# A change to a kernel

A Trainium2 kernel in raw Bass. Each change is traced through the code before it is run; then its result is given, and at the end why.

## The inputs

From the reference program:

~~~python
kernel_name = 'mk_prb_d1_jaxref_r4_a9d5df'
~~~

The reference program's inputs, by name, type and shape:

~~~text
L0_attn_x: float32 [8, 512, 256]
L0_attn_ln1_g: float32 [256]
L0_attn_ln1_b: float32 [256]
L0_attn_ln2_g: float32 [256]
L0_attn_ln2_b: float32 [256]
L0_attn_att_time_mix: float32 [1, 1, 256]
L0_attn_att_combined_mix: float32 [1, 1, 256]
L0_attn_time_decay: float32 [256]
L0_attn_time_first: float32 [256]
L0_attn_Wk: float32 [256, 256]
L0_attn_Wv: float32 [256, 256]
L0_attn_Wr: float32 [256, 256]
L0_attn_Wo: float32 [256, 256]
L0_attn_ffn_time_mix: float32 [1, 1, 256]
L0_attn_ffn_combined_mix: float32 [1, 1, 256]
L0_attn_Fk: float32 [1024, 256]
L0_attn_Fv: float32 [256, 1024]
L0_attn_Fr: float32 [256, 256]
L0_ffn_norm_weight: float32 [256]
L0_ffn_router_weight: float32 [16, 256]
L0_ffn_router_bias: float32 [16]
L0_ffn_fc1_weight: float32 [16, 1024, 256]
L0_ffn_fc1_bias: float32 [16, 1024]
L0_ffn_fc2_weight: float32 [16, 256, 1024]
L0_ffn_fc2_bias: float32 [16, 256]
~~~

## The kernel

This version passes the check below. Parts that the changes do not touch are left out, as marked.

~~~python
import numpy as np
import concourse.bass as bass
from concourse import mybir
from contextlib import ExitStack
F32, F32R, BF16, I32 = mybir.dt.float32, mybir.dt.float32r, mybir.dt.bfloat16, mybir.dt.int32
U32 = mybir.dt.uint32
ALU, ACT, AX = mybir.AluOpType, mybir.ActivationFunctionType, mybir.AxisListType
P = 128
NSEQ, T, C = 8, 512, 256
N = NSEQ * T
CC = C // P
TT = T // P
NT = N // P
H = 4 * C
HF = H // P
E, F, CAP = 16, 1024, N // 16
FF = F // P
HALVES = CAP // P
SEG = P // E
ROW = C + E
# ... lines 21 to 24 left out
DVE_PASS = 39
(LN1_G, LN1_B, LN2_G, LN2_B, TM1, CM1, TM2, CM2, DECAY, FIRST, NORM_W) = range(11)
# ... lines 27 to 32 left out
def build(nc, x, params, w_proj, w_fk, w_fv, router_w, router_b, fc1, fc1_b, fc2, fc2_b, const, bits_i, bits_f, out):
    rows = nc.dram_tensor("token_rows", (N, ROW), F32).ap()
# ... lines 35 to 37 left out
    with ctx:
        def sb(name, shape, dt=F32):
            return ctx.enter_context(nc.sbuf_tensor(name, shape, dt))
        def sem(name):
            return ctx.enter_context(nc.semaphore(name))
        prm = sb("prm", [P, 11, CC])
# ... lines 44 to 47 left out
        shift1 = sb("shift1", [P, CC])
        shift2 = sb("shift2", [P, CC])
# ... lines 50 to 61 left out
        idx = sb("idx", [P, 2 * E], U32)
        stat = sb("stat", [P, 10, NT])
        st = sb("st", [P, NT, 6])
        st2 = sb("st2", [P, TT, 6])
# ... lines 66 to 87 stand in the diff
            at[0] += n
            assert at[0] <= ARENA, at[0]
            return arena[:, at[0] - n:at[0]]
# ... lines 91 to 97 stand in the diff
        xres, obuf = (take(TT * C).rearrange("p (j c) -> p j c", j=TT) for _ in range(2))
        z2 = x4T.rearrange("p c t -> p (c t)").rearrange("p (j c) -> p j c", j=TT)
        at[0] = 0
        xall = take(NT * C)
# ... lines 102 to 108 stand in the diff
        lt, ex, pt, pm, mt = (take(NT * E) for _ in range(5))
        ph_i, pl_i = (take(NT * E).bitcast(I32) for _ in range(2))
        ph, pl = (take(NT * E // 2).bitcast(BF16) for _ in range(2))
# ... lines 112 to 118 stand in the diff
        idf = take(32).rearrange("p (g k) -> p g k", g=2)
        idr = take(P)[0:2 * E]
        at[0] = 0
        w1 = [zT[:, 0:2048].rearrange("p (c f) -> p c f", c=CC), zT[:, 4096:6144].rearrange("p (c f) -> p c f", c=CC)]
# ... lines 123 to 141 stand in the diff
        z_ready, zT_psum, zT_ready = sem("z_ready"), sem("zT_psum"), sem("zT_ready")
        lg_psum, lg_ready = sem("lg_psum"), sem("lg_ready")
        z_stored = [sem("z_stored0"), sem("z_stored1")]
        lg_stored = [sem("lg_stored0"), sem("lg_stored1")]
        xsel_in = sem("xsel_in")
        x1_ready, u1_ready, xm1_ready, u1_used = sem("x1_ready"), sem("u1_ready"), sem("xm1_ready"), sem("u1_used")
        k_done, r_done, v_done = sem("k_done"), sem("r_done"), sem("v_done")
        ek_ready, th_ready, v_used, th_used = sem("ek_ready"), sem("th_ready"), sem("v_used"), sem("th_used")
# ... lines 150 to 157 stand in the diff
        xres_in, out_stored = sem("xres_in"), sem("out_stored")
        cnt_ready, total_done = sem("cnt_ready"), sem("total_done")
        tok_psum, exp_ready, gates_ready, gates_stored = (sem(n) for n in (
            "tok_psum", "exp_ready", "gates_ready", "gates_stored"))
        sub_ready = sem("sub_ready")
        tail_cnt, tail_psum, onehots_ready, ids_psum = (sem(n) for n in (
            "tail_cnt", "tail_psum", "onehots_ready", "ids_psum"))
# ... lines 165 to 174 stand in the diff
            nc.tensor.matmul(o, wh, xl, start=False, stop=False)
            return nc.tensor.matmul(o, wl, xh, start=False, stop=stop)
        class Chain:
            def __init__(self, eng, s, per_round=()):
                self.eng, self.s, self.base, self.n = eng, s, 0, 0
                self.per_round = list(per_round)
            def step(self, ins):
                self.n += 1
                return ins.then_inc(self.s, 1)
            def join(self, behind=0):
                self.eng.wait_ge(self.s, self.base + (self.n - behind))
            def link(self, ins):
                self.step(ins)
                self.join()
                return ins
            def begin(self):
                self.start, self.base, self.n = self.base + self.n, 0, 0
                self.per, self.i = self.per_round.pop(0), 0
            def round(self, i):
                assert self.i == 0 or self.n == self.per, (self.n, self.per)
                self.base, self.n, self.i = self.start + i * self.per, 0, 1
            def end(self, rounds):
                assert self.n == self.per, (self.n, self.per)
                self.base, self.n = self.start + rounds * self.per, 0
        def after(eng, signal, value):
            if not (isinstance(value, int) and value <= 0):
                eng.wait_ge(signal, value)
        def tell(eng, ins, signal, value):
            ins.then_inc(signal, 1)
            eng.wait_ge(signal, value)
# ... lines 205 to 212 left out
        def pairs(eng, chain, n, body):
            chain.begin()
            for k in range(2):
                chain.round(k)
                body(k, k, True)
            with eng.Fori(1, n // 2) as j:
                for k in range(2):
# ... lines 220 to 225 stand in the diff
            x_t = x.rearrange("(g t p) c -> g p t c", g=4, p=P)
            sp.dma_start(cst[:, :], const).then_inc(const_in, 16)
            sp.dma_start(prm[:, :, :], params).then_inc(const_in, 16)
            for g in range(4):
                sp.dma_start(xall[:, g * 2048:(g + 1) * 2048].rearrange("p (t c) -> p t c", c=C), x_t[g]).then_inc(x_in[g], 16)
            sp.dma_start(rw[:, :, :], router_w).then_inc(router_in, 16)
            sp.dma_start(rb[:, :], router_b).then_inc(router_in, 16)
            sp.dma_start(bit_i[:, :], bits_i).then_inc(router_in, 16)
# ... lines 234 to 240 stand in the diff
                    sp.wait_ge(z_ready, 2 * j + k + 1)
                    sp.dma_start(z_rows[bass.ds(2 * j + k, 1), :, :, 0:C].rearrange("b p j r -> (b p) j r"), zst[k]).then_inc(z_stored[k], 16)
                    sp.wait_ge(lg_ready, 2 * j + k + 1)
                    sp.dma_start(logit_rows[bass.ds(2 * j + k, 1), :, :].rearrange("b e t -> (b e) t"), lgs[k]).then_inc(lg_stored[k], 16)
            for k in range(2):
                sp.wait_ge(lg_stored[k], 16 * NSEQ // 2)
                sp.wait_ge(z_stored[k], 16 * NSEQ // 2)
# ... lines 248 to 252 left out
            with sp.Fori(0, NSEQ - 1) as b:
                sp.wait_ge(out_ready, b + 1)
                sp.dma_start(out_b[bass.ds(b, 1), :, :, :].rearrange("b p j c -> (b p) j c"), obuf).then_inc(out_stored, 16)
                sp.wait_ge(out_stored, 16 * (b + 1))
                sp.dma_start(xres, x_b[bass.ds(b + 1, 1), :, :, :].rearrange("b p j c -> (b p) j c")).then_inc(xres_in, 16)
# ... lines 258 to 266 stand in the diff
            for q in range(TT):
                sp.dma_start(gate_rows[:, q, :, C:ROW],
                             gates[:, q * SEG * E:(q + 1) * SEG * E].rearrange("p (s e) -> p s e", e=E)).then_inc(gates_stored, 16)
            sp.wait_ge(ids_ready, 1)
            ids_v = index_rows.rearrange("(g e) (h l) -> (e h) g l", g=2, l=16)
            for g in range(2):
                sp.dma_start(ids_v[:, g, :], idf[:, g, :]).then_inc(ids_stored, 16)
# ... lines 274 to 331 stand in the diff
            ch.link(A.activation(decay[:, :], decay[:, :], ACT.Exp, scale=-1.0))
            A.activation(first[:, :], prm[:, FIRST, :], ACT.Exp).then_inc(mixing_ready, 1)
            act.wait_ge(router_in, 64)
            def stage_a(b, k, early):
                pair = (K_, V_)[k]
                act.wait_ge(zT_psum, b + 1)
                A.activation(zT_c[:, :, bass.ds(b * T, T)], pair[:, :, :], ACT.Copy).then_inc(zT_ready, 1)
# ... lines 339 to 341 left out
                A.activation(lgs[k], R_[0:E, k, :], ACT.Identity, bias=rb[:, 0:1]).then_inc(lg_ready, 1)
            pairs(act, ch, NSEQ, stage_a)
            def mix_in(b, k):
                for c in range(CC):
                    ch.step(A.activation(x1p[k][:, c, 1:T + 1], zT_c[:, c, bass.ds(b * T, T)], ACT.Identity,
# ... lines 347 to 353 stand in the diff
                A.activation(ek, ek, ACT.Exp).then_inc(ek_ready, 1)
                act.wait_ge(r_done, b + 1)
                after(act, y_ready, b)
                A.activation(th, R_[:, :, :], ACT.Tanh, scale=0.5).then_inc(th_ready, 1)
            def ffn(b):
                act.wait_ge(fr_done, b + 1)
                A.activation(thf, R_[:, :, :], ACT.Tanh, scale=0.5).then_inc(thf_ready, 1)
# ... lines 361 to 372 stand in the diff
                for j in range(TT):
                    last = A.activation(z2[:, j, :], K_[:, j // 2, (j % 2) * C:(j % 2 + 1) * C], ACT.Identity,
                                        scale=sm[:, 5, j:j + 1], bias=sm[:, 6, j:j + 1])
                last.then_inc(z2_ready, 1)
                act.wait_ge(z2T_done, b + 1)
                after(act, x4_ready, b)
                for c in range(CC):
                    last = A.activation(x3p[:, c, 1:T + 1], V_[:, c, :], ACT.Identity,
                                        scale=prm[:, LN2_G, c:c + 1], bias=prm[:, LN2_B, c:c + 1])
                last.then_inc(x3_ready, 1)
# ... lines 383 to 389 stand in the diff
            attention(0)
            mix_in(1, 1)
            norm2(0)
            def one(b, k):
                attention(b)
                last_one = isinstance(b, int)
                if not last_one:
                    act.wait_ge(x2_ready, b)
                    act.wait_ge(xm1_ready, b + 1)
                    mix_in(b + 1, 1 - k)
                ffn(b - 1)
                norm2(b)
            passes(act, ch, one)
# ... lines 403 to 427 stand in the diff
            M = nc.tensor
            pe.wait_ge(const_in, 32)
            def stage_a(b, k, early):
                pair = (K_, V_)[k]
                pe.wait_ge(z_ready, b + 1)
                if not early:
                    pe.wait_ge(zT_ready, b - 1)
                for j in range(TT):
                    for c in range(CC):
                        last = M.transpose(pair[:, c, j * P:(j + 1) * P], zst[k][:, j, c * P:(c + 1) * P], ident)
                last.then_inc(zT_psum, 1)
# ... lines 439 to 443 left out
                for c in range(CC):
                    last = M.matmul(R_[0:E, k, :], rwn[:, c, :], zT_c[:, c, bass.ds(b * T, T)], start=(c == 0), stop=(c == CC - 1))
                last.then_inc(lg_psum, 1)
# ... lines 447 to 451 left out
            def project(w, out_pair, sig):
                for m in range(CC):
                    for c in range(CC):
                        o = slice(m * P, (m + 1) * P)
                        last = product3(out_pair[:, m, :], wproj_h[:, w, c, o], wproj_l[:, w, c, o],
                                        *(v[:, c, :] for v in ((y_h, y_l) if w == 3 else (xm2_h, xm2_l) if w == 4 else (xm1_h, xm1_l))),
                                        start=(c == 0), stop=(c == CC - 1))
                last.then_inc(sig, 1)
            def kvr(b):
                pe.wait_ge(xm1_ready, b + 1)
                after(pe, z2_ready, b)
                project(0, K_, k_done)
                project(2, R_, r_done)
# ... lines 465 to 474 stand in the diff
                    pe.wait_ge(th_ready, b + 2)
                project(4, R_, fr_done)
                for f in range(HF):
                    if f >= 2:
                        pe.wait_ge(relu_done, b * HF + f - 1)
                    elif search and f == 0:
                        pe.wait_ge(ek_ready, b + 2)
                    for c in range(CC):
                        o = slice(f * P, (f + 1) * P)
                        last = product3(K_[:, f % 2, :], wfk_h[:, c, o], wfk_l[:, c, o], xm2_h[:, c, :], xm2_l[:, c, :],
                                        start=(c == 0), stop=(c == CC - 1))
                    last.then_inc(fk_done, 1)
                    if search and f % 2 == 0:
                        step_total(b, f // 2)
                    if f >= 2:
                        hidden_out(b, f - 2)
# ... lines 491 to 497 stand in the diff
                    total().then_inc(total_done, 1)
            def attention_out(b):
                pe.wait_ge(y_ready, b + 1)
                project(3, V_, wo_done)
            def to_tokens(pair, src, sig):
                for j in range(TT):
                    for c in range(CC):
                        last = M.transpose(pair[:, j // 2, (j % 2) * C + c * P:(j % 2) * C + (c + 1) * P],
                                           src[:, c, j * P:(j + 1) * P], ident)
                last.then_inc(sig, 1)
            def x4_tokens(b):
                pe.wait_ge(x4_ready, b + 1)
                pe.wait_ge(thf_ready, b + 1)
                to_tokens(R_, x4T, x4tok)
            def norm2(b):
# ... lines 513 to 516 left out
                for c in range(CC):
                    for j in range(TT):
                        last = M.transpose(V_[:, c, j * P:(j + 1) * P], z2[:, j, c * P:(c + 1) * P], ident)
                last.then_inc(z2T_done, 1)
# ... lines 521 to 533 left out
            for q in range(TT):
                last = M.transpose(K_[:, 0, q * P:(q + 1) * P], xsel[:, q * P:(q + 1) * P], ident)
            last.then_inc(tok_psum, 1)
            pe.wait_ge(tail_cnt, 1)
            M.matmul(V_[:, 0, 0:2], cst[:, BLOCK:BLOCK + P], cnt[:, 0:2], start=True, stop=True)
            M.matmul(V_[:, 0, 4:6], cst[:, TRI:TRI + P], cnt[:, 0:2], start=True, stop=True).then_inc(tail_psum, 1)
            pe.wait_ge(tail_cnt, 2)
            M.matmul(V_[:, 0, 0:1], cst[:, TRI:TRI + P], cnt[:, 0:1], start=True, stop=True).then_inc(tail_psum, 1)
            pe.wait_ge(tail_cnt, 3)
            for q in range(TT):
                last = M.transpose(V_[:, 1, q * P:(q + 1) * P], pos[:, q * P:(q + 1) * P], ident)
            last.then_inc(tail_psum, 1)
            pe.wait_ge(onehots_ready, 1)
            for n in range(NT):
                for g in range(2):
                    lo, hi = (n * E + g * 8) * 16, (n * E + g * 8 + 8) * 16
                    last = M.matmul(O_[:, g, 0:256], onehot[:, lo:hi], place[:, 2 * lo:2 * hi], start=(n == 0), stop=(n == NT - 1))
# ... lines 551 to 592 stand in the diff
                dve.wait_ge(x_in[g], 16)
                for t in range(8 * g, 8 * g + 8):
                    ins = V.bn_stats(st[:, t, :], xall[:, t * C:(t + 1) * C])
            ch.link(ins)
            def moments(s, mean, dif, m2, var, tmp):
                ch.step(V.tensor_tensor(mean, s[:, :, 1], s[:, :, 4], ALU.add))
# ... lines 599 to 604 left out
            V.tensor_scalar(stat[:, 3, :], stat[:, 7, :], EPS, None, ALU.add).then_inc(var_ready, 1)
# ... lines 606 to 608 left out
            V.tensor_scalar(stat[:, 5, :], stat[:, 8, :], EPS, None, ALU.add).then_inc(var2_ready, 1)
# ... lines 610 to 614 left out
            for c in range(CC):
                ins = V.tensor_scalar(rwn[:, c, :], rw[:, c, :], prm[:, NORM_W, c:c + 1], None, ALU.mult)
            ins.then_inc(rwn_ready, 1)
# ... lines 618 to 620 left out
            def stage_a(b, k, early):
# ... lines 622 to 624 left out
                for j in range(TT):
                    t = b * TT + j
                    ins = V.tensor_scalar(zst[k][:, j, :], xall[:, bass.ds(t * C, C)], stat[:, 8, bass.ds(t, 1)],
                                          stat[:, 9, bass.ds(t, 1)], ALU.mult, ALU.add)
                ins.then_inc(z_ready, 1)
            pairs(dve, ch, NSEQ, stage_a)
            dve.wait_ge(proj_in, 16)
            ch.link(V.tensor_scalar(raw_proj[:, 3, :, :], raw_proj[:, 3, :, :], 0.5, None, ALU.mult))
            ch.link(V.tensor_copy(wproj_h[:, :, :, :], raw_proj))
            ch.step(V.tensor_tensor(wproj_l[:, :, :, :], raw_proj, wproj_h[:, :, :, :].bitcast(F32), ALU.subtract))
            dve.wait_ge(fk_in, 16)
# ... lines 636 to 642 stand in the diff
                dve.wait_ge(lg_stored[k], 8 * NSEQ)
            for v in (*x1p, x3p):
# ... lines 645 to 647 left out
            tell(dve, V.memset(bp[:, :, 0:1], 0.0), arena_b, 1)
            dve.wait_ge(xsel_in, 16)
            V.tensor_scalar(junk[:, :], xsel[:, :], 0.0, None, ALU.is_ge, ALU.add, accum_out=cnt[:, 0:1]).then_inc(cnt_ready, 1)
# ... lines 651 to 665 left out
            def mix(b, src, u, shift, cm, hi, lo, ready):
                ch.step(V.scalar_tensor_tensor(xm[:, 0, :], src[:, 0, 0:T], shift[:, 0:1], u[:, 0, :], ALU.mult, ALU.add))
                ch.link(V.scalar_tensor_tensor(xm[:, 1, :], src[:, 1, 0:T], shift[:, 1:2], u[:, 1, :], ALU.mult, ALU.add))
                ch.link(V.scalar_tensor_tensor(xm[:, 1, :], src[:, 1, 2:T + 2], prm[:, cm, 1:2], xm[:, 1, :], ALU.mult, ALU.add))
                ch.link(V.tensor_copy(hi[:, :, :], xm))
                tell(dve, V.tensor_tensor(lo[:, :, :], xm, hi[:, :, :].bitcast(F32), ALU.subtract), ready, b + 1)
            def wkv(b, search):
                dve.wait_ge(k_done, b + 1)
                V.tensor_scalar(ek, K_[:, :, :], K_CLAMP, None, ALU.min).then_inc(clamp_ready, 1)
# ... lines 675 to 704 left out
                after(dve, wo_done, b)
                ch.link(V.tensor_copy(y_h[:, :, :], kv))
                if search:
                    decide(b, 4)
# ... lines 709 to 717 stand in the diff
            def ffn_out(b):
                dve.wait_ge(x4tok, b + 1)
                dve.wait_ge(xres_in, 16 * b + 16)
                tell(dve, V.tensor_tensor(obuf.rearrange("p (a j) c -> p a (j c)", a=2), R_[:, :, :],
                                        xres.rearrange("p (a j) c -> p a (j c)", a=2), ALU.add), out_ready, b + 1)
# ... lines 723 to 725 left out
            def norm2(b):
                dve.wait_ge(x2tok, b + 1)
                after(dve, z2_ready, b)
                for j in range(TT):
                    ins = V.bn_stats(st2[:, j, :], K_[:, j // 2, (j % 2) * C:(j % 2 + 1) * C])
                ch.link(ins)
                moments(st2, sm[:, 0, :], sm[:, 1, :], sm[:, 2, :], sm[:, 3, :], sm[:, 7, :])
                V.tensor_scalar(sm[:, 4, :], sm[:, 3, :], EPS, None, ALU.add).then_inc(v2_ready, 1)
                dve.wait_ge(r2_ready, b + 1)
# ... lines 735 to 741 stand in the diff
            mix1(1, 1)
            residual1(0, 0)
# ... lines 744 to 761 left out
            dve.wait_ge(out_stored, 16 * NSEQ)
# ... lines 763 to 809 left out
            tell(dve, V.tensor_scalar(place_v[:, :, 0, :], place_v[:, :, 0, :], cst[:, PCOL:PCOL + 1], None, ALU.mult), onehots_ready, 1)
            dve.wait_ge(ids_psum, 1)
            for g in range(2):
                ch.link(V.tensor_tensor(diag, O_[:, g, 0:256].rearrange("p (e k) -> p e k", e=8),
                                        cst[:, DIAG:DIAG + 8].unsqueeze(2).to_broadcast([P, 8, 32]), ALU.mult))
                ch.link(V.tensor_reduce(ids[:, g, :], diag.rearrange("p e k -> p k e"), AX.X, ALU.add))
# ... lines 816 to 832 stand in the diff
    A = {k: np.asarray(v) for k, v in inputs.items()}
    a = {k[len("L0_attn_"):]: v for k, v in A.items() if k.startswith("L0_attn_")}
    m = {k[len("L0_ffn_"):]: v for k, v in A.items() if k.startswith("L0_ffn_")}
# ... lines 836 to 879 left out
~~~

## The check

Each version is built for the chip and then run in the instruction-level simulator with its race detector on. The run must end, and the outputs must be finite and agree with the reference within bounds. A version can fail by a data race, a semaphore race, a deadlock, NaN or inf, wrong values, a read of memory that it has not written, or a refusal by the build. The simulator fills memory that was never written with NaN and refuses most reads of bytes that still belong to an earlier tile.

## Change 1, to the kernel above

~~~diff
--- before.py
+++ after.py
@@ -66,22 +66,27 @@
         sm = sb("sm", [P, 8, TT])
         negh = sb("negh", [P, NT])
         junk = sb("junk", [P, T], BF16)
-        hr = [sb(f"hr{i}", [P, T]) for i in range(2)]
-        wproj_h = sb("wproj_h", [P, 5, CC, C], F32R)
-        wproj_l = sb("wproj_l", [P, 5, CC, C], F32R)
-        wfk_h = sb("wfk_h", [P, CC, H], F32R)
-        wfk_l = sb("wfk_l", [P, CC, H], F32R)
-        xm1_h = sb("xm1_h", [P, CC, T], F32R)
-        xm1_l = sb("xm1_l", [P, CC, T], F32R)
-        xm2_h = sb("xm2_h", [P, CC, T], F32R)
-        xm2_l = sb("xm2_l", [P, CC, T], F32R)
-        y_h = sb("y_h", [P, CC, T], F32R)
-        y_l = sb("y_l", [P, CC, T], F32R)
-        wfv = sb("wfv", [P, HF, C])
+        hr, h32 = ([sb(f"{n}{i}", [P, T]) for i in range(2)] for n in ("hr", "h"))
+        ROUNDED = 22528
+        rounded = sb("rounded", [P, ROUNDED], F32R)
+        taken = [0]
+        def round_take(n):
+            taken[0] += n
+            assert taken[0] <= ROUNDED, taken[0]
+            return rounded[:, taken[0] - n:taken[0]]
+        wproj_h, wproj_l = (round_take(5 * CC * C).rearrange("p (w c o) -> p w c o", w=5, c=CC) for _ in range(2))
+        wfk_h, wfk_l = (round_take(CC * H).rearrange("p (c o) -> p c o", c=CC) for _ in range(2))
+        wfv_h, wfv_l = (round_take(HF * C).rearrange("p (f o) -> p f o", f=HF) for _ in range(2))
+        xm1_h, xm1_l, xm2_h, xm2_l, y_h, y_l = (round_take(CC * T).rearrange("p (c t) -> p c t", c=CC) for _ in range(6))
+        h_h, h_l = ([round_take(T) for _ in range(3)] for _ in range(2))
+        taken[0] = 0
+        w1_h, w1_l = ([round_take(CC * F).rearrange("p (c f) -> p c f", c=CC) for _ in range(2)] for _ in range(2))
+        w2_h, w2_l = ([round_take(FF * C).rearrange("p (f d) -> p f d", f=FF) for _ in range(2)] for _ in range(2))
+        xe_h, xe_l = ([round_take(CC * CAP).rearrange("p (c n) -> p c n", c=CC) for _ in range(2)] for _ in range(2))
+        he_h, he_l = ([round_take(2 * CAP).rearrange("p (i n) -> p i n", i=2) for _ in range(FF // 2)] for _ in range(2))
         zT = sb("zT", [P, CC * N])
         zT_c = zT[:, :].rearrange("p (c n) -> p c n", c=CC)
-        hid = sb("hid", [P, HF, T])
-        ARENA = 19340
+        ARENA = 17200
         arena = sb("arena", [P, ARENA])
         at = [0]
         def take(n):
@@ -91,7 +96,8 @@
         x1p = [take(CC * (T + 2)).rearrange("p (c t) -> p c t", c=CC) for _ in range(2)]
         def chunks():
             return take(CC * T).rearrange("p (c t) -> p c t", c=CC)
-        u1, u2, xm, ek, th, kv, num, den, x2T, thf, x4T = (chunks() for _ in range(11))
+        u, xm, ek, th, kv, num, den, thf, x4T = (chunks() for _ in range(9))
+        x2T = kv
         ap = take(CC * (T + 1)).rearrange("p (c t) -> p c t", c=CC)
         bp = take(CC * (T + 1)).rearrange("p (c t) -> p c t", c=CC)
         x3p = take(CC * (T + 2)).rearrange("p (c t) -> p c t", c=CC)
@@ -102,7 +108,8 @@
         zst = [take(TT * C).rearrange("p (j c) -> p j c", j=TT) for _ in range(2)]
         raw_proj = take(5 * CC * C).rearrange("p (w c o) -> p w c o", w=5, c=CC)
         raw_fk = take(CC * H).rearrange("p (c o) -> p c o", c=CC)
-        lgs = [take(T)[0:E] for _ in range(2)]
+        raw_fv = take(HF * C).rearrange("p (f o) -> p f o", f=HF)
+        lgs = [hr[k][0:E, :] for k in range(2)]
         at[0] = 0
         gt, eq, eqpre, mask, pre, pos = (take(T) for _ in range(6))
         ones = take(T)
@@ -112,7 +119,7 @@
         smx = take(4 * NT).rearrange("p (k n) -> p k n", k=4)
         iota_b = take(8).bitcast(BF16)
         tile_b = take(NT // 2).bitcast(BF16)
-        onehot = hid[:, :, :].rearrange("p f t -> p (f t)").bitcast(BF16)
+        onehot = zT[:, 4096:8192].bitcast(BF16)
         place = take(NT * E * 16).bitcast(BF16)
         diag = take(2 * P).rearrange("p (e k) -> p e k", e=8)
         ids = take(2 * 32).rearrange("p (g k) -> p g k", g=2)
@@ -123,19 +130,21 @@
         w2 = [zT[:, 2048:4096].rearrange("p (f d) -> p f d", f=FF), zT[:, 6144:8192].rearrange("p (f d) -> p f d", f=FF)]
         xe = [take(HALVES * ROW).rearrange("p (h r) -> p h r", h=HALVES) for _ in range(2)]
         xeT = [take(CC * CAP).rearrange("p (c n) -> p c n", c=CC) for _ in range(2)]
-        he = [take(FF * CAP).rearrange("p (f n) -> p f n", f=FF) for _ in range(2)]
-        ye = [take(HALVES * C).rearrange("p (h d) -> p h d", h=HALVES) for _ in range(2)]
+        he = [take(2 * CAP).rearrange("p (i n) -> p i n", i=2) for _ in range(2)]
+        ye = take(HALVES * C).rearrange("p (h d) -> p h d", h=HALVES)
         yg = [take(HALVES * C).rearrange("p (h d) -> p h d", h=HALVES) for _ in range(2)]
         b2 = [take(C) for _ in range(2)]
         b1f = take(E * FF)
         b1 = b1f.rearrange("p (e f) -> p e f", e=E)
-        idx2 = sb("idx2", [P, 2, 2], U32)
+        gate = take(2 * HALVES).rearrange("p (k h) -> p k h", k=2)
+        idx_g = sb("idx_g", [P, 2, HALVES], U32)
+        idx_s = sb("idx_s", [P, 2, HALVES], U32)
         ps = [ctx.enter_context(nc.psum_tensor(f"pair{i}", [P, 2, T], F32)) for i in range(4)]
         K_, V_, R_, O_ = ps
         const_in, proj_in, fk_in, fv_in, router_in, b1_in = (sem(n) for n in (
             "const_in", "proj_in", "fk_in", "fv_in", "router_in", "b1_in"))
         x_in = [sem(f"x_in{g}") for g in range(4)]
-        dve_done, act_done, pool_done = sem("dve_done"), sem("act_done"), sem("pool_done")
+        dve_done, act_done = sem("dve_done"), sem("act_done")
         zero_done, var_ready, rstd_ready, var2_ready, rstd2_ready = (sem(n) for n in (
             "zero_done", "var_ready", "rstd_ready", "var2_ready", "rstd2_ready"))
         arena_b, mixing_ready = sem("arena_b"), sem("mixing_ready")
@@ -150,8 +159,9 @@
         y_ready, wo_done, x2_ready, x2tok = sem("y_ready"), sem("wo_done"), sem("x2_ready"), sem("x2tok")
         v2_ready, r2_ready, ln2_ready = sem("v2_ready"), sem("r2_ready"), sem("ln2_ready")
         z2_ready, z2T_done, u2_ready, xm2_ready = sem("z2_ready"), sem("z2T_done"), sem("u2_ready"), sem("xm2_ready")
-        fr_done, thf_ready, fk_done, relu_done, h_ready, fv_done = (sem(n) for n in (
-            "fr_done", "thf_ready", "fk_done", "relu_done", "h_ready", "fv_done"))
+        fr_done, thf_ready, fk_done, relu_done, hh_ready = (sem(n) for n in (
+            "fr_done", "thf_ready", "fk_done", "relu_done", "hh_ready"))
+        hl_ready, h_used = sem("hl_ready"), sem("h_used")
         clamp_ready = sem("clamp_ready")
         x3_ready, rwn_ready = sem("x3_ready"), sem("rwn_ready")
         x4_ready, x4tok, out_ready = sem("x4_ready"), sem("x4tok"), sem("out_ready")
@@ -165,10 +175,13 @@
         ids_ready, ids_stored, idr_in, idT_psum, idx_ready = (sem(n) for n in (
             "ids_ready", "ids_stored", "idr_in", "idT_psum", "idx_ready"))
         w1_in, w2_in, b2_in = ([sem(f"{n}_in{i}") for i in range(2)] for n in ("w1", "w2", "b2"))
-        idx2_early, idx2_ready = sem("idx2_early"), sem("idx2_ready")
+        idx_g_early, idx_g_ready, idx_s_early, idx_s_ready = (sem(n) for n in (
+            "idx_g_early", "idx_g_ready", "idx_s_early", "idx_s_ready"))
         rows_in = [sem("rows_in0"), sem("rows_in1")]
-        xeT_psum, xeT_ready, fc1_done, he_ready, fc2_done, ye_ready, yg_ready = (sem(n) for n in (
-            "xeT_psum", "xeT_ready", "fc1_done", "he_ready", "fc2_done", "ye_ready", "yg_ready"))
+        w1h_ready, w1l_ready, w2h_ready, w2l_ready = (sem(n) for n in ("w1h_ready", "w1l_ready", "w2h_ready", "w2l_ready"))
+        xeT_psum, xeT_ready, xeh_ready, xel_ready = (sem(n) for n in ("xeT_psum", "xeT_ready", "xeh_ready", "xel_ready"))
+        fc1_done, gelu_done, heh_ready, hel_ready, fc2_done, ye_ready, yg_ready = (sem(n) for n in (
+            "fc1_done", "gelu_done", "heh_ready", "hel_ready", "fc2_done", "ye_ready", "yg_ready"))
         added = sem("added")
         def product3(o, wh, wl, xh, xl, start, stop):
             nc.tensor.matmul(o, wh, xh, start=start, stop=False)
@@ -220,6 +233,16 @@
                     chain.round(2 * j + k)
                     body(2 * j + k, k, False)
             chain.end(n)
+        def first_of(i):
+            return isinstance(i, int) and i == 0
+        def last_of(i, n):
+            return isinstance(i, int) and i == n - 1
+        def experts(eng, body):
+            body(0, 0)
+            with eng.Fori(0, (E - 2) // 2) as j:
+                for k in range(2):
+                    body(1 + 2 * j + k, (1 + k) % 2)
+            body(E - 1, (E - 1) % 2)
         block = ctx.enter_context(nc.Block())
         @block.sync
         def _(sp):
@@ -234,7 +257,7 @@
             sp.dma_start(bit_f[:, :], bits_f).then_inc(router_in, 16)
             sp.dma_start(raw_proj, w_proj).then_inc(proj_in, 16)
             sp.dma_start(raw_fk, w_fk).then_inc(fk_in, 16)
-            sp.dma_start(wfv[:, :, :], w_fv).then_inc(fv_in, 16)
+            sp.dma_start(raw_fv, w_fv).then_inc(fv_in, 16)
             z_rows = rows.rearrange("(b j p) r -> b p j r", b=NSEQ, p=P)
             with sp.Fori(0, NSEQ // 2) as j:
                 for k in range(2):
@@ -258,9 +281,8 @@
             sp.wait_ge(out_ready, NSEQ)
             sp.dma_start(out_b[NSEQ - 1], obuf).then_inc(out_stored, 16)
             sp.wait_ge(u1_ready, NSEQ)
-            for k in range(2):
-                sp.dma_start(w1[k], fc1[k]).then_inc(w1_in[k], 16)
-                sp.dma_start(w2[k], fc2[k]).then_inc(w2_in[k], 16)
+            sp.dma_start(w1[0], fc1[0]).then_inc(w1_in[0], 16)
+            sp.dma_start(w2[0], fc2[0]).then_inc(w2_in[0], 16)
             sp.wait_ge(out_stored, 16 * NSEQ)
             sp.wait_ge(gates_ready, 1)
             gate_rows = rows.rearrange("(s q p) r -> p q s r", s=SEG, p=P)
@@ -274,58 +296,78 @@
             sp.wait_ge(ids_stored, 32)
             sp.dma_start(idr, index_rows.rearrange("e (h n) -> (e h) n", n=P)).then_inc(idr_in, 16)
             sp.wait_ge(idx_ready, 1)
+            sp.dma_start(w1[1], fc1[1]).then_inc(w1_in[1], 16)
             sp.dma_start(b1, fc1_b).then_inc(b1_in, 16)
+            sp.dma_start(w2[1], fc2[1]).then_inc(w2_in[1], 16)
             for k in range(2):
                 sp.dma_start(b2[k], fc2_b[k:k + 1, :].to_broadcast([P, C])).then_inc(b2_in[k], 16)
             with sp.Fori(1, E // 2) as j:
                 for k in range(2):
                     e = 2 * j + k
-                    sp.wait_ge(fc2_done, e - 1)
+                    sp.wait_ge(w1l_ready, e - 1)
                     sp.dma_start(w1[k], fc1[bass.ds(e, 1), :, :, :].rearrange("e p c f -> (e p) c f")).then_inc(w1_in[k], 16)
+                    sp.wait_ge(w2l_ready, e - 1)
                     sp.dma_start(w2[k], fc2[bass.ds(e, 1), :, :, :].rearrange("e p f d -> (e p) f d")).then_inc(w2_in[k], 16)
                     sp.wait_ge(ye_ready, e - 1)
                     sp.dma_start(b2[k], fc2_b[bass.ds(e, 1), :].to_broadcast([P, C])).then_inc(b2_in[k], 16)
         @block.gpsimd
         def _(pool):
-            ch = Chain(pool, pool_done, [0])
             G = nc.gpsimd
             pool.wait_ge(zero_done, 1)
             pool.wait_ge(var_ready, 1)
             G.tensor_tensor(stat[:, 4, :], stat[:, 3, :], negh[:, :], ALU.pow).then_inc(rstd_ready, 1)
             pool.wait_ge(var2_ready, 1)
             G.tensor_tensor(stat[:, 6, :], stat[:, 5, :], negh[:, :], ALU.pow).then_inc(rstd2_ready, 1)
-            with pool.Fori(0, NSEQ) as b:
+            def rstd2(b):
                 pool.wait_ge(v2_ready, b + 1)
                 G.tensor_tensor(sm[:, 5, :], sm[:, 4, :], negh[:, 0:TT], ALU.pow).then_inc(r2_ready, 1)
-            for q in range(1):
-                pool.wait_ge(gates_stored, 16 * TT)
+            def hidden_low(b):
+                for f in range(HF):
+                    pool.wait_ge(hh_ready, b * HF + f + 1)
+                    G.tensor_tensor(h_l[f % 3], h32[f % 2][:, :], h_h[f % 3].bitcast(F32), ALU.subtract).then_inc(hl_ready, 1)
+            rstd2(0)
+            with pool.Fori(1, NSEQ) as b:
+                hidden_low(b - 1)
+                rstd2(b)
+            hidden_low(NSEQ - 1)
+            pool.wait_ge(gates_stored, 16 * TT)
+            pool.wait_ge(idx_ready, 1)
+            pool.wait_ge(out_stored, 16 * NSEQ)
+            def gather(e, k):
+                early = isinstance(e, int) and e < 2
+                after(pool, xel_ready, 0 if early else e - 1)
+                G.tensor_copy(idx_g[:, k, :], idx[:, bass.ds(2 * e, 2)]).then_inc(idx_g_early if early else idx_g_ready, 1)
                 pool.wait_ge(idx_ready, 1)
-                pool.wait_ge(out_stored, 16 * NSEQ)
+                pool.wait_ge(*((idx_g_early, e + 1) if early else (idx_g_ready, e - 1)))
+                for h in range(HALVES):
+                    G.indirect_dma_start(out=xe[k][:, h, :], out_offset=None, in_=rows,
+                                         in_offset=bass.IndirectOffsetOnAxis(ap=idx_g[:, k, h:h + 1], axis=0)).then_inc(rows_in[k], 16)
             def scatter(e, k):
-                pool.wait_ge(idx_ready, 1)
                 pool.wait_ge(yg_ready, e + 1)
                 after(pool, added, 2 * 16 * e)
+                G.tensor_copy(idx_s[:, k, :], idx[:, bass.ds(2 * e, 2)]).then_inc(idx_s_ready, 1)
+                pool.wait_ge(idx_ready, 1)
+                pool.wait_ge(idx_s_ready, e + 1)
                 for h in range(HALVES):
-                    G.indirect_dma_start(out=out, out_offset=bass.IndirectOffsetOnAxis(ap=idx2[:, k, h:h + 1], axis=0),
+                    G.indirect_dma_start(out=out, out_offset=bass.IndirectOffsetOnAxis(ap=idx_s[:, k, h:h + 1], axis=0),
                                          in_=yg[k][:, h, :], in_offset=None, compute_op=ALU.add).then_inc(added, 16)
-            def slot(e, k, early):
-                if not early:
-                    pool.wait_ge(yg_ready, e - 1)
-                    pool.wait_ge(added, 2 * 16 * (e - 1))
-                G.tensor_copy(idx2[:, k, :], idx[:, bass.ds(2 * e, 2)]).then_inc(idx2_early if early else idx2_ready, 1)
-                pool.wait_ge(idx_ready, 1)
-                pool.wait_ge(*((idx2_early, e + 1) if early else (idx2_ready, e - 1)))
-                for h in range(HALVES):
-                    G.indirect_dma_start(out=xe[k][:, h, :], out_offset=None, in_=rows,
-                                         in_offset=bass.IndirectOffsetOnAxis(ap=idx2[:, k, h:h + 1], axis=0)).then_inc(rows_in[k], 16)
-                if not (early and k == 0):
+            def w1_low(e, k):
+                pool.wait_ge(w1h_ready, e + 1)
+                G.tensor_tensor(w1_l[k], w1[k], w1_h[k].bitcast(F32), ALU.subtract).then_inc(w1l_ready, 1)
+            def slot(e, k):
+                if not last_of(e, E):
+                    gather(e + 1, 1 - k)
+                    w1_low(e + 1, 1 - k)
+                if not first_of(e):
                     scatter(e - 1, 1 - k)
-            pairs(pool, ch, E, slot)
+            gather(0, 0)
+            w1_low(0, 0)
+            experts(pool, slot)
             scatter(E - 1, 1)
             pool.wait_ge(added, 2 * 16 * E)
         @block.scalar
         def _(act):
-            ch = Chain(act, act_done, [0, 2, 0])
+            ch = Chain(act, act_done, [0, 2])
             A = nc.scalar
             act.wait_ge(const_in, 32)
             ch.link(A.activation(decay[:, :], prm[:, DECAY, :], ACT.Exp))
@@ -347,7 +389,7 @@
                                          scale=prm[:, LN1_G, c:c + 1], bias=prm[:, LN1_B, c:c + 1]))
                 ch.join()
                 for c in range(CC):
-                    last = A.activation(u1[:, c, :], x1p[k][:, c, 1:T + 1], ACT.Copy, scale=prm[:, TM1, c:c + 1])
+                    last = A.activation(u[:, c, :], x1p[k][:, c, 1:T + 1], ACT.Copy, scale=prm[:, TM1, c:c + 1])
                 last.then_inc(u1_ready, 1)
             def attention(b):
                 act.wait_ge(clamp_ready, b + 1)
@@ -361,12 +403,18 @@
                 for f in range(HF + 1):
                     if f < HF:
                         if f >= 2:
-                            act.wait_ge(h_ready, b * HF + f - 1)
+                            act.wait_ge(hh_ready, b * HF + f - 1)
                         act.wait_ge(fk_done, b * HF + f + 1)
                         A.activation(hr[f % 2][:, :], K_[:, f % 2, :], ACT.Relu).then_inc(relu_done, 1)
                     if f > 0:
                         act.wait_ge(relu_done, b * HF + f)
-                        A.activation(hid[:, f - 1, :], hr[(f - 1) % 2][:, :], ACT.Square).then_inc(h_ready, 1)
+                        g = f - 1
+                        if g >= 2:
+                            act.wait_ge(hl_ready, b * HF + g - 1)
+                        if g >= 3:
+                            act.wait_ge(h_used, b * HF + g - 2)
+                        A.activation(h32[g % 2][:, :], hr[g % 2][:, :], ACT.Square)
+                        A.activation(h_h[g % 3], hr[g % 2][:, :], ACT.Square).then_inc(hh_ready, 1)
             def norm2(b):
                 act.wait_ge(ln2_ready, b + 1)
                 after(act, z2T_done, b)
@@ -383,7 +431,7 @@
                 act.wait_ge(x3_ready, b + 1)
                 after(act, xm2_ready, b)
                 for c in range(CC):
-                    last = A.activation(u2[:, c, :], x3p[:, c, 1:T + 1], ACT.Copy, scale=prm[:, TM2, c:c + 1])
+                    last = A.activation(u[:, c, :], x3p[:, c, 1:T + 1], ACT.Copy, scale=prm[:, TM2, c:c + 1])
                 last.then_inc(u2_ready, 1)
             act.wait_ge(arena_b, 1)
             mix_in(0, 0)
@@ -403,25 +451,47 @@
             ffn(NSEQ - 1)
             act.wait_ge(sub_ready, 1)
             A.activation(ex, lt, ACT.Exp).then_inc(exp_ready, 1)
-            act.wait_ge(b1_in, 16)
-            def slot(e, k, early):
+            def w_high(e, k, w, w_h, w_in, used, ready):
+                act.wait_ge(w_in[k], 8 * (e - k) + 16)
+                after(act, used, 4 * (e - 1))
+                A.activation(w_h[k], w[k], ACT.Copy).then_inc(ready, 1)
+            def w1_high(e, k):
+                w_high(e, k, w1, w1_h, w1_in, fc1_done, w1h_ready)
+            def w2_high(e, k):
+                w_high(e, k, w2, w2_h, w2_in, fc2_done, w2h_ready)
+            def rows_to_channels(e, k):
                 act.wait_ge(xeT_psum, e + 1)
-                if not early:
-                    act.wait_ge(fc1_done, 4 * (e - 1))
+                after(act, xel_ready, e - 1)
                 for c in range(CC):
                     last = A.activation(xeT[k][:, c, :], K_[:, k, c * CAP:(c + 1) * CAP], ACT.Copy,
                                         scale=prm[:, NORM_W, c:c + 1])
                 last.then_inc(xeT_ready, 1)
-                if not early:
-                    act.wait_ge(fc2_done, e - 1)
-                for fp in range(FF // 2):
-                    act.wait_ge(fc1_done, 4 * e + fp + 1)
-                    bank = (V_, R_)[fp // 2]
-                    for i in range(2):
-                        last = A.activation(he[k][:, 2 * fp + i, :], bank[:, fp % 2, i * CAP:(i + 1) * CAP], ACT.Gelu,
-                                            bias=b1f[:, bass.ds(e * FF + 2 * fp + i, 1)])
-                    last.then_inc(he_ready, 1)
-            pairs(act, ch, E, slot)
+            def gelu(e, fp):
+                act.wait_ge(fc1_done, 4 * e + fp + 1)
+                if not (first_of(e) and fp < 2):
+                    act.wait_ge(hel_ready, 4 * e + fp - 1)
+                for i in range(2):
+                    last = A.activation(he[fp % 2][:, i, :], V_[:, fp % 2, i * CAP:(i + 1) * CAP], ACT.Gelu,
+                                        bias=b1f[:, bass.ds(e * FF + 2 * fp + i, 1)])
+                last.then_inc(gelu_done, 1)
+            def slot(e, k):
+                more = not last_of(e, E)
+                gelu(e, 0)
+                if more:
+                    w1_high(e + 1, 1 - k)
+                gelu(e, 1)
+                if more:
+                    rows_to_channels(e + 1, 1 - k)
+                gelu(e, 2)
+                if more:
+                    w2_high(e + 1, 1 - k)
+                gelu(e, 3)
+            act.wait_ge(idx_ready, 1)
+            w1_high(0, 0)
+            w2_high(0, 0)
+            rows_to_channels(0, 0)
+            act.wait_ge(b1_in, 16)
+            experts(act, slot)
         @block.tensor
         def _(pe):
             ch = Chain(pe, act_done, [0, 0, 0])
@@ -465,10 +535,12 @@
                 after(pe, u2_ready, b)
                 project(1, V_, v_done)
             def hidden_out(b, f):
-                pe.wait_ge(h_ready, b * HF + f + 1)
+                pe.wait_ge(hl_ready, b * HF + f + 1)
                 for m in range(CC):
-                    last = M.matmul(O_[:, m, :], wfv[:, f, m * P:(m + 1) * P], hid[:, f, :], start=(f == 0), stop=(f == HF - 1))
-                return last
+                    o = slice(m * P, (m + 1) * P)
+                    last = product3(O_[:, m, :], wfv_h[:, f, o], wfv_l[:, f, o], h_h[f % 3], h_l[f % 3],
+                                    start=(f == 0), stop=(f == HF - 1))
+                last.then_inc(h_used, 1)
             def ffn(b, search):
                 pe.wait_ge(xm2_ready, b + 1)
                 if search:
@@ -491,7 +563,7 @@
                 if search:
                     step_total(b, 4)
                 hidden_out(b, HF - 2)
-                hidden_out(b, HF - 1).then_inc(fv_done, 1)
+                hidden_out(b, HF - 1)
             def step_total(b, i):
                 if i < STEPS:
                     pe.wait_ge(cnt_ready, b * STEPS + i + 2)
@@ -551,42 +623,58 @@
             last.then_inc(ids_psum, 1)
             pe.wait_ge(idr_in, 16)
             M.transpose(K_[:, 1, 0:2 * E], idr, cst[0:2 * E, IDENT:IDENT + 2 * E]).then_inc(idT_psum, 1)
-            pe.wait_ge(idx_ready, 1)
-            def back(e, k):
-                pe.wait_ge(he_ready, 4 * (e + 1))
-                pe.wait_ge(w2_in[k], 8 * (e - k) + 16)
-                for h in range(HALVES):
-                    for f in range(FF):
-                        last = M.matmul(O_[:, k, h * C:(h + 1) * C], he[k][:, f, h * P:(h + 1) * P], w2[k][:, f, :],
-                                        start=(f == 0), stop=(f == FF - 1))
-                last.then_inc(fc2_done, 1)
-            def slot(e, k, early):
+            def rows_to_channels(e, k):
                 pe.wait_ge(rows_in[k], 16 * (e - k) + 32)
-                if not early:
-                    pe.wait_ge(xeT_ready, e - 1)
+                after(pe, xeT_ready, e - 1)
                 for c in range(CC):
                     for h in range(HALVES):
                         last = M.transpose(K_[:, k, c * CAP + h * P:c * CAP + (h + 1) * P], xe[k][:, h, c * P:(c + 1) * P], ident)
                 last.then_inc(xeT_psum, 1)
-                pe.wait_ge(xeT_ready, e + 1)
-                pe.wait_ge(w1_in[k], 8 * (e - k) + 16)
-                for fp in range(FF // 2):
-                    bank = (V_, R_)[fp // 2]
-                    if not (early and k == 0):
-                        pe.wait_ge(he_ready, 4 * (e - 1) + fp + 1)
-                    for i in range(2):
-                        f = 2 * fp + i
-                        for c in range(CC):
-                            last = M.matmul(bank[:, fp % 2, i * CAP:(i + 1) * CAP], w1[k][:, c, f * P:(f + 1) * P], xeT[k][:, c, :],
-                                            start=(c == 0), stop=(c == CC - 1))
-                    last.then_inc(fc1_done, 1)
-                if not (early and k == 0):
-                    back(e - 1, 1 - k)
-            pairs(pe, ch, E, slot)
-            back(E - 1, 1)
+            def fc1_pair(e, k, fp):
+                if fp == 0:
+                    pe.wait_ge(w1l_ready, e + 1)
+                    pe.wait_ge(xel_ready, e + 1)
+                if not (first_of(e) and fp < 2):
+                    pe.wait_ge(gelu_done, 4 * e + fp - 1)
+                for i in range(2):
+                    f = slice((2 * fp + i) * P, (2 * fp + i + 1) * P)
+                    for c in range(CC):
+                        last = product3(V_[:, fp % 2, i * CAP:(i + 1) * CAP], w1_h[k][:, c, f], w1_l[k][:, c, f],
+                                        xe_h[k][:, c, :], xe_l[k][:, c, :], start=(c == 0), stop=(c == CC - 1))
+                last.then_inc(fc1_done, 1)
+            def fc2_pair(e, k, fp):
+                if fp == 0:
+                    pe.wait_ge(w2l_ready, e + 1)
+                    after(pe, ye_ready, e - 1)
+                pe.wait_ge(hel_ready, 4 * e + fp + 1)
+                for i in range(2):
+                    for h in range(HALVES):
+                        t = slice(h * P, (h + 1) * P)
+                        last = product3((R_, O_)[k][:, h, 0:C], he_h[fp][:, i, t], he_l[fp][:, i, t],
+                                        w2_h[k][:, 2 * fp + i, :], w2_l[k][:, 2 * fp + i, :],
+                                        start=(fp == 0 and i == 0), stop=(fp == 3 and i == 1))
+                last.then_inc(fc2_done, 1)
+            def slot(e, k):
+                fc1_pair(e, k, 0)
+                if not first_of(e):
+                    fc2_pair(e - 1, 1 - k, 2)
+                fc1_pair(e, k, 1)
+                if not first_of(e):
+                    fc2_pair(e - 1, 1 - k, 3)
+                if not last_of(e, E):
+                    rows_to_channels(e + 1, 1 - k)
+                fc1_pair(e, k, 2)
+                fc2_pair(e, k, 0)
+                fc1_pair(e, k, 3)
+                fc2_pair(e, k, 1)
+            pe.wait_ge(idx_ready, 1)
+            rows_to_channels(0, 0)
+            experts(pe, slot)
+            fc2_pair(E - 1, 1, 2)
+            fc2_pair(E - 1, 1, 3)
         @block.vector
         def _(dve):
-            ch = Chain(dve, dve_done, [0, DVE_PASS, 0])
+            ch = Chain(dve, dve_done, [0, DVE_PASS])
             V = nc.vector
             V.memset(negh[:, :], -0.5).then_inc(zero_done, 1)
             for g in range(4):
@@ -636,7 +724,9 @@
             ch.link(V.tensor_copy(wfk_h[:, :, :], raw_fk))
             ch.step(V.tensor_tensor(wfk_l[:, :, :], raw_fk, wfk_h[:, :, :].bitcast(F32), ALU.subtract))
             dve.wait_ge(fv_in, 16)
-            ch.link(V.tensor_scalar(wfv[:, :, :], wfv[:, :, :], 0.5, None, ALU.mult))
+            ch.link(V.tensor_scalar(raw_fv, raw_fv, 0.5, None, ALU.mult))
+            ch.link(V.tensor_copy(wfv_h[:, :, :], raw_fv))
+            ch.step(V.tensor_tensor(wfv_l[:, :, :], raw_fv, wfv_h[:, :, :].bitcast(F32), ALU.subtract))
             dve.wait_ge(zT_psum, NSEQ)
             for k in range(2):
                 dve.wait_ge(z_stored[k], 8 * NSEQ)
@@ -709,9 +799,9 @@
                 tell(dve, V.tensor_tensor(y_l[:, :, :], kv, y_h[:, :, :].bitcast(F32), ALU.subtract), y_ready, b + 1)
             def mix1(b, k):
                 dve.wait_ge(u1_ready, b + 1)
-                mix(b, x1p[k], u1, shift1, CM1, xm1_h, xm1_l, xm1_ready)
+                mix(b, x1p[k], u, shift1, CM1, xm1_h, xm1_l, xm1_ready)
             def ffn_end(b):
-                dve.wait_ge(fv_done, b + 1)
+                dve.wait_ge(h_used, HF * (b + 1))
                 dve.wait_ge(thf_ready, b + 1)
                 ch.link(V.scalar_tensor_tensor(x4T, thf, 1.0, O_[:, :, :], ALU.add, ALU.mult))
                 tell(dve, V.tensor_tensor(x4T, x4T, x3p[:, :, 1:T + 1], ALU.add), x4_ready, b + 1)
@@ -735,7 +825,7 @@
                 tell(dve, V.scalar_tensor_tensor(sm[:, 6, :], sm[:, 0, :], -1.0, sm[:, 5, :], ALU.mult, ALU.mult), ln2_ready, b + 1)
             def mix2(b):
                 dve.wait_ge(u2_ready, b + 1)
-                mix(b, x3p, u2, shift2, CM2, xm2_h, xm2_l, xm2_ready)
+                mix(b, x3p, u, shift2, CM2, xm2_h, xm2_l, xm2_ready)
             dve.wait_ge(mixing_ready, 1)
             mix1(0, 0)
             wkv(0, False)
@@ -816,17 +906,46 @@
             tell(dve, V.scalar_tensor_tensor(idf, ids[:, :, 16:32], float(P), ids[:, :, 0:16], ALU.mult, ALU.add), ids_ready, 1)
             dve.wait_ge(idT_psum, 1)
             V.tensor_copy(idx[:, :], K_[:, 1, 0:2 * E]).then_inc(idx_ready, 1)
-            def slot(e, k, early):
-                dve.wait_ge(fc2_done, e + 1)
+            def split_rows(e, k):
+                V.tensor_copy(gate[:, k, :], xe[k][:, :, bass.ds(e + C, 1)].rearrange("p h o -> p (h o)"))
+                dve.wait_ge(xeT_ready, e + 1)
+                after(dve, fc1_done, 4 * (e - 1))
+                tell(dve, V.tensor_copy(xe_h[k], xeT[k]), xeh_ready, e + 1)
+                V.tensor_tensor(xe_l[k], xeT[k], xe_h[k].bitcast(F32), ALU.subtract).then_inc(xel_ready, 1)
+            def split_hidden(e, fp):
+                dve.wait_ge(gelu_done, 4 * e + fp + 1)
+                if not first_of(e):
+                    dve.wait_ge(fc2_done, 4 * e + fp - 3)
+                tell(dve, V.tensor_copy(he_h[fp], he[fp % 2]), heh_ready, 4 * e + fp + 1)
+                V.tensor_tensor(he_l[fp], he[fp % 2], he_h[fp].bitcast(F32), ALU.subtract).then_inc(hel_ready, 1)
+            def w2_low(e, k):
+                dve.wait_ge(w2h_ready, e + 1)
+                V.tensor_tensor(w2_l[k], w2[k], w2_h[k].bitcast(F32), ALU.subtract).then_inc(w2l_ready, 1)
+            def result(e, k):
+                dve.wait_ge(fc2_done, 4 * e + 4)
                 dve.wait_ge(b2_in[k], 8 * (e - k) + 16)
-                if not early:
-                    dve.wait_ge(added, 2 * 16 * (e - 1))
-                tell(dve, V.tensor_tensor(ye[k], O_[:, k, :].rearrange("p (h d) -> p h d", h=HALVES),
-                                        b2[k].unsqueeze(1).to_broadcast([P, HALVES, C]), ALU.add), ye_ready, e + 1)
+                after(dve, idx_s_ready, e)
+                tell(dve, V.tensor_tensor(ye, (R_, O_)[k][:, :, 0:C], b2[k].unsqueeze(1).to_broadcast([P, HALVES, C]), ALU.add),
+                     ye_ready, e + 1)
                 for h in range(HALVES):
-                    ins = V.tensor_scalar(yg[k][:, h, :], ye[k][:, h, :], xe[k][:, h, bass.ds(e + C, 1)], None, ALU.mult)
-                ins.then_inc(yg_ready, 1)
-            pairs(dve, ch, E, slot)
+                    ins = V.tensor_scalar(yg[k][:, h, :], ye[:, h, :], gate[:, k, h:h + 1], None, ALU.mult)
+                tell(dve, ins, yg_ready, e + 1)
+            def slot(e, k):
+                more = not last_of(e, E)
+                split_hidden(e, 0)
+                split_hidden(e, 1)
+                if not first_of(e):
+                    result(e - 1, 1 - k)
+                if more:
+                    split_rows(e + 1, 1 - k)
+                split_hidden(e, 2)
+                if more:
+                    w2_low(e + 1, 1 - k)
+                split_hidden(e, 3)
+            split_rows(0, 0)
+            w2_low(0, 0)
+            experts(dve, slot)
+            result(E - 1, 1)
 def kernel(**inputs):
     import concourse.bacc as bacc
     from concourse.bass_utils import run_bass_kernel_spmd
~~~

### Trace

1. The diff in order.
   - Rounded operands move into one `rounded` tensor with two overlaid layouts. `h32`, `h_h`, `h_l` and split `wfv` are new, and `hid` goes.
   - The arena shrinks to 17200. `u1` and `u2` become `u`, `x2T = kv`, `raw_fv` is added, and `lgs` lives in `hr`.
   - `onehot` moves to `zT[:, 4096:8192]`. The expert buffers are rebuilt with `he`, one `ye`, `gate`, `idx_g` and `idx_s`.
   - Semaphores: `hh_ready`, `hl_ready` and `h_used` replace `h_ready` and `fv_done`; new ones serve the expert splits.
   - The `experts` driver peels slots 0 and 15. SP moves the `w1[1]` and `w2[1]` loads behind `idx_ready`.
   - Pool gets `hidden_low`, `gather`, `w1_low` and `scatter`. ACT gets the double Square, `w_high` and `gelu`. PE uses `product3` in `hidden_out`, `fc1_pair` and `fc2_pair`. DVE gets `split_rows`, `split_hidden`, `w2_low` and `result`.

2. Space. `rounded`, first layout: 5120 + 4096 + 4096 + 6144 + 3072 = 22528. Second: 8192 + 8192 + 2048 + 4096 = 22528. Both equal the limit exactly.
   Arena, pass layout: 2056 + 9216 + 2052 + 1028 + 2048 = 16400. Stage layout: 8192 + 2048 + 2560 + 2048 + 2048 = 16896. Tail layout ends at 16504, expert layout at 5316. All fit in 17200.
   Bytes of the changed tensors: before, 4096 + 20480 + 16384 + 24576 + 8192 + 16384 + 32768 + 77360 = 200240. After, 8192 + 90112 + 32768 + 68800 = 199872. The index tensors add 16 net, so the sum does not grow.

3. Does `xres` now meet unfinished bytes? It was at 16400..17424, clear of every raw buffer. It is now at 14352..15376, over the end of `raw_fk` (12800..14848) and the start of `raw_fv` (14848..16896). The first `xres` load and whatever wait precedes it are among lines 248 to 252, left out. No finding can rest on that.

4. `u` shared. ACT `norm2(0)` writes it after `ln2_ready` 1. DVE runs `mix1(1, 1)` and then `residual1(0, 0)`, and `mix` ends in a `tell` that waits, so the first reader is finished. In the other direction, `mix_in(b + 1)` follows `attention(b)`, which waits `clamp_ready` b+1. The search in `wkv(b)` needs totals from PE `ffn(b-1)`, which waits `xm2_ready` b, so `mix2(b-1)` apparently precedes the clamp. The DVE pass order itself is left out.

5. `x2T = kv`. `wkv(b)` follows `k_done` b+1; PE posts that after `z2_ready` b, and `z2_ready` follows the x2 transposes through `x2tok` and `ln2_ready`. `y_l` has read `kv` on DVE and its `tell` has waited. The visible edges order the reuse.

6. Hidden pipeline, b=0. For g=2, ACT writes `h32[0]` after `hl_ready` 1, and Pool's subtract for f=0 is its reader. For g=3, `h_h[0]` is rewritten after `h_used` 1, the PE read of f=0. Pool rewrites `h_l[0]` after `hh_ready` 4, which carries that same wait. For g=0 of the next b, the `fr_done`/`fk_done` sequence on PE follows all of the previous `hidden_out` calls in matmul order, and the previous `h32` subtracts are implied by their `hl_ready` waits there. Relu for f=2 waits `hh_ready` 1, and both Squares on the in-order ACT queue precede or carry that signal. Closed.

7. `onehot` in zT and the loads. `w1[0]` and `w2[0]` fill 0..4096 after `u1_ready` NSEQ, the last copy out of zT. `w1[1]` and `w2[1]` fill 4096..8192 after `idx_ready`, which follows the one-hot matmuls through `ids_psum`. `lgs` inside `hr`: DVE waits `lg_stored[k]` 64 before `arena_b`, and ACT waits `arena_b`. Both hold.

8. Expert PSUM. `fc1_pair(e, fp)` waits `gelu_done` 4e+fp-1, which counts the gelu two pairs back in the same V_ bank: e=1, fp=0 gives 3, e=15, fp=3 gives 62. `fc2_pair` keeps groups h=0 and h=1 in separate banks of R_ or O_, so the one `start` per bank clears nothing open. It waits `ye_ready` e-1, the reader of the same pair two experts ago. `product3` operands are SBUF and the output is PSUM, which is legal.

9. Expert `yg`. `result(e)` waits `idx_s_ready` e. The copy in `scatter(e-1)` follows `added` 32(e-1), so scatter e-2, the last reader of `yg[k]`, has landed. No cycle appears: Pool slot e issues gather e+1, w1_low e+1, then scatter e-1, whose `yg_ready` e comes from DVE slot e after two `split_hidden` calls.

10. Who writes `xe[k]` before `split_rows` reads it? The body starts:
    `V.tensor_copy(gate[:, k, :], xe[k][:, :, bass.ds(e + C, 1)]...)`
    and only the next line is `dve.wait_ge(xeT_ready, e + 1)`.
    The writer is the Pool gather, `G.indirect_dma_start(out=xe[k][:, h, :] ...).then_inc(rows_in[k], 16)`. Only PE waits `rows_in[k]`, in `rows_to_channels`. DVE could learn of the landing through `xeT_psum` to `xeT_ready`, but that wait comes after the copy.

11. First trip, e=0, k=0. DVE issues `V.tensor_copy(idx[:, :], ...).then_inc(idx_ready, 1)` and then the gate copy with nothing between. Pool's `gather(0, 0)` can only start once that same `idx_ready` reaches 1, and its DMA takes about a microsecond or more to the first byte. The read covers arena columns 256 and 528, while the DMA writes 0..544. No edge joins the read to the DMA in either direction: `rows_in[0]` 32 is not awaited, and the gather waits `idx_ready`, posted by an instruction ahead of the copy.

12. Could an earlier wait cover it? Before `split_rows(0, 0)`, DVE's last wait is `idT_psum` 1, earlier than the gather. Middle trip, slot 3 calling `split_rows(4, 1 - k)`: DVE has waited `gelu_done` 14, `fc2_done` 12, `b2_in` and `idx_s_ready` 2. None implies `rows_in` for expert 4. PE reaches `rows_to_channels(e + 1)` only after `fc2_pair(e - 1, 3)`, so even `fc2_done` 12 precedes that wait. Last trip, `split_rows(15, 1)`, is the same.

13. The old code read `xe[k][:, h, bass.ds(e + C, 1)]` after `fc2_done` e+1, which lay downstream of `rows_in`. Moving the read into `split_rows` ahead of its wait dropped that chain. The stale bytes at e=0 are finite leftovers of `gt` and `eq` in the one `arena` tensor, so an unwritten-memory report is unlikely. Wrong gates would follow, but the unordered pair comes first.

14. The fault in steps 10 to 12 is on every schedule: a DVE read and a gather DMA write of `xe[0]` with nothing ordering them. The `xres` overlap of step 3 is only possible, and would be the same class. The forecast is a data race reported in the expert phase, or earlier if the hidden `xres` load has no wait.

Verdict before the run: it fails with a data race (chance of passing: 4 in 100).

### Result

The version failed with a data race.

~~~text
RaceCondition: Single-core race (core 0)
WRITE(arena) without proper synchronization with prior op READ(arena) which is DVE instruction #581, but this WRITE is only synchronized with DVE instructions through #580. The current op is SDMA packets on SWDGE queue 0 (qPoolDynamic) engines 0,1,2,3,4,5,6,7,8,9,10,11,12,13,14,15 (#0 on engine 0).
Prior Instruction I-3740 : DVE TensorCopy out=[dt.float32@arena_set+5312:[[17200, 128], [1, 2]]] in=[dt.float32@arena_set+256:[[17200, 128], [272, 2]]] 
Current Instruction I-275 :  PL DMACopy out=[dt.float32@arena_set:[[17200, 128], [1, 272]]] in=[dt.float32@token_rows_set:[[272, 4096], [1, 272]], dt.uint32@idx_g_set:[[4, 128], [1, 1]], R[Pool_last_index_273]] queue=qPoolDynamic mode=Copy oob_is_err=True cce_op=AluOpType.bypass single_packet=False ant_dge_precooked=False  update:S[rows_in0]+=16
~~~

## Trying a fix

Steps 10 to 12 found it. DVE #581, the TensorCopy from arena+256 into arena+5312, is the gate copy of `split_rows(0, 0)`. The gather's arena write follows only #580, the copy carrying `idx_ready`. The gate copy must come after the `xeT_ready` wait.

~~~diff
--- before.py
+++ after.py
@@ -908,6 +908,6 @@
             V.tensor_copy(idx[:, :], K_[:, 1, 0:2 * E]).then_inc(idx_ready, 1)
             def split_rows(e, k):
+                dve.wait_ge(xeT_ready, e + 1)
                 V.tensor_copy(gate[:, k, :], xe[k][:, :, bass.ds(e + C, 1)].rearrange("p h o -> p (h o)"))
-                dve.wait_ge(xeT_ready, e + 1)
                 after(dve, fc1_done, 4 * (e - 1))
                 tell(dve, V.tensor_copy(xe_h[k], xeT[k]), xeh_ready, e + 1)
~~~

The chain `rows_in[k]`, `xeT_psum`, `xeT_ready` now puts both gather halves before the gate read. The gather two experts later waits for `xel_ready`, signalled by a later DVE instruction, so the reverse direction is ordered too. `result(e - 1)` still reads `gate` before slot e rewrites it. No count or space changes, and the wait only swaps places with the copy, so no new cycle arises. The remaining risk is a later expert-phase fault hidden by this one. Chance of passing: 86 in 100.

The patched version passed the check.

The run confirms that waiting on `xeT_ready` before the gate copy removes the race, and that no further fault shows in the check; the patched version was not run on a chip. The patch cures the fault. It gives up only the chance to copy the gates before the ScalarE channel copies finish. A wait on `rows_in[k]` for `16 * (e - k) + 32` before the copy would also order it.

## Why change 1 failed

The rule comes from the code and the message: a read of `xe[k]` must follow the completion of the gather that fills it. Before the change, the `fc2_done` wait ahead of the gate read supplied this through the PE's wait on `rows_in[k]`.

A chip would be harmed (not run). The Trainium skill's DMA page says data has landed only once the full semaphore increment has arrived, so on the first trip, where the gather waits for `idx_ready` from the instruction just before the copy, the early copy would take old arena values as gates.

The trace in hindsight. Steps 10, 11 and 12 decided it, and they hold. The space totals, the tail end of 16504, and the waits `gelu_done` 14, `fc2_done` 12 and `idx_s_ready` 2 recount correctly.

Step 3 rested on left-out lines, and step 4 on a DVE pass order that is left out. The patched version keeps the `xres` overlap, the shared `u` and `x2T = kv`, and the check raised nothing against them. That settles those doubts for the check only.

To carry over. When a late read of a DMA-filled buffer is moved to an earlier point, check that a wait derived from that DMA's completion stands before the read itself, not merely before the next instruction in the same helper. Begin with the first trip, where no wait from an earlier trip can cover it.
